# Finer Vector-engine scan stages, with the next group's first pieces scanned inside the list compaction

A Trainium2 kernel in raw Bass, reviewed for correctness before it was run.

## The reference

~~~python
import numpy as np
import jax
import jax.numpy as jnp
def _softmax(x, axis=-1):
    return jax.nn.softmax(x, axis=axis)
def _gelu(x):
    return jax.nn.gelu(x, approximate=True)
def _silu(x):
    return jax.nn.silu(x)
def _sigmoid(x):
    return jax.nn.sigmoid(x)
def _layernorm(x, axis=-1, eps=1e-05):
    m = jnp.mean(x, axis=axis, keepdims=True)
    v = jnp.var(x, axis=axis, keepdims=True)
    return (x - m) / jnp.sqrt(v + eps)
def _scatter_add(tgt, idx, src, axis=0):
    return tgt.at[idx].add(src)
def _segment_sum(src, seg, n):
    return jax.ops.segment_sum(src, seg, n)
kernel_name = 'mk_adj_resnorm_d2_adj_r2_2f37e4'
def setup_inputs(seed: int=0):
    np.random.seed(seed)
    _w = jnp.asarray
    def _rec_inputs():
        import jax
        import jax.numpy as jnp
        _gk = jax.random.key(seed)
        x = -0.001003 + 1 * jax.random.normal(jax.random.fold_in(_gk, 1), (6144, 128), jnp.float32)
        _w = (1.0 + jnp.arange(6144, dtype=jnp.float32)) ** (-0.5)
        _w = _w / _w.mean()
        _pij = jnp.clip(0.000325521 * _w[:, None] * _w[None, :], 0.0, 1.0)
        _a = jax.random.uniform(jax.random.fold_in(_gk, 2), (6144, 6144)) < _pij
        adj = _a.astype(jnp.int32)
        return (x, adj)
    x, adj = _rec_inputs()
    def _L0_gnn_setup():
        import jax, jax.numpy as jnp
        import numpy as np
        M = 6144
        N = 6144
        D = 128
        TEMPERATURE = 0.07
        NEG_PAD = jnp.float32(-2 ** 32 + 1)
        key = jax.random.key(seed)
        k1, k2, k3, k4 = jax.random.split(key, 4)
        xx_anchor = jax.random.normal(k1, (M, D), dtype=jnp.float32)
        inp = jax.random.normal(k2, (N, D), dtype=jnp.float32)
        adj = (jax.random.uniform(k3, (M, N)) < 0.002).astype(jnp.int32)
        limit = jnp.sqrt(6.0 / (D + D)).astype(jnp.float32)
        weight = jax.random.uniform(k4, (D, D), minval=-limit, maxval=limit, dtype=jnp.float32)
        return {'xx_anchor': xx_anchor, 'input': inp, 'adj': adj, 'weight': weight}
    _L0_gnn_all = _L0_gnn_setup()
    _L0_gnn_in = {k: v for k, v in _L0_gnn_all.items() if k in ('input', 'weight')}
    del _L0_gnn_all
    def _L1_gnn_setup():
        import jax, jax.numpy as jnp
        import numpy as np
        NEG_INF = -9000000000000000.0
        LEAKY_SLOPE = 0.01
        key = jax.random.key(seed)
        k1, k2, k3, k4 = jax.random.split(key, 4)
        N, F = (4096, 128)
        inp = jax.random.normal(k1, (N, F), dtype=jnp.float32)
        adj = jax.random.randint(k2, (N, N), 0, 2, dtype=jnp.int32)
        gain = 1.414
        limW = gain * np.sqrt(6.0 / (F + F))
        W = jax.random.uniform(k3, (F, F), minval=-limW, maxval=limW, dtype=jnp.float32)
        lima = gain * np.sqrt(6.0 / (2 * F + 1))
        a = jax.random.uniform(k4, (2 * F, 1), minval=-lima, maxval=lima, dtype=jnp.float32)
        return {'input': inp, 'adj': adj, 'W': W, 'a': a}
    _L1_gnn_all = _L1_gnn_setup()
    _L1_gnn_in = {k: v for k, v in _L1_gnn_all.items() if k in ('W', 'a')}
    del _L1_gnn_all
    return {'x': x, 'adj': adj, 'L0_gnn_input': _L0_gnn_in['input'], 'L0_gnn_weight': _L0_gnn_in['weight'], 'L1_gnn_W': _L1_gnn_in['W'], 'L1_gnn_a': _L1_gnn_in['a']}
def reference(x, adj, L0_gnn_input, L0_gnn_weight, L1_gnn_W, L1_gnn_a):
    import jax
    import jax.numpy as jnp
    def _L0_gnn_ref(xx_anchor, input, adj, weight):
        import jax, jax.numpy as jnp
        import numpy as np
        M = 6144
        N = 6144
        D = 128
        TEMPERATURE = 0.07
        NEG_PAD = jnp.float32(-2 ** 32 + 1)
        anchor_adj = jnp.einsum('md,de,ne->mn', xx_anchor, weight, input)
        scores = jnp.where(adj > 0, anchor_adj, NEG_PAD)
        atten = jax.nn.softmax(scores / TEMPERATURE, axis=1)
        return atten @ input
    def _L1_gnn_ref(input, adj, W, a):
        import jax, jax.numpy as jnp
        import numpy as np
        NEG_INF = -9000000000000000.0
        LEAKY_SLOPE = 0.01
        F_ = W.shape[0]
        h = input @ W
        a1, a2 = (a[:F_, 0], a[F_:, 0])
        s1 = h @ a1
        s2 = h @ a2
        e = jax.nn.leaky_relu(s1[:, None] + s2[None, :], negative_slope=LEAKY_SLOPE)
        masked = jnp.where(adj > 0, e, jnp.float32(NEG_INF))
        attention = jax.nn.softmax(masked, axis=1)
        return attention @ h
    x = _layernorm(x + _L0_gnn_ref(x, L0_gnn_input, adj, L0_gnn_weight), axis=-1)
    x = _layernorm(x + _L1_gnn_ref(x, adj, L1_gnn_W, L1_gnn_a), axis=-1)
    return x
_drawn_inputs = setup_inputs
def setup_inputs(seed=0):
    import zlib
    import numpy as np
    out = dict(_drawn_inputs(seed))
    spreads = {}
    factors = {}
    for name, (base, spread) in spreads.items():
        noise = np.random.default_rng([zlib.crc32(name.encode()), seed]).standard_normal(out[name].shape)
        drawn = base * np.exp(spread * noise) if base else spread * noise
        out[name] = jnp.asarray(drawn.astype(out[name].dtype))
    for name, factor in factors.items():
        out[name] = (out[name] * factor).astype(out[name].dtype)
    return out
~~~

## The kernel before

This version passed the check below.

Parts that the change does not touch are left out, as marked.

~~~python
from contextlib import ExitStack, contextmanager
import concourse.bass as bass
from concourse import mybir
P = 128
U = 3
W = 2 * U
SUB = 3
G = SUB * P
PIECES = 12
AHEAD = 3
RING = 3
V_STAGES = ((0, 2), (2, 6), (6, 9))
A_STAGES = ((9, 10), (10, 11), (11, 12))
V_PIECES = V_STAGES[-1][-1]
A_PIECES = PIECES - V_PIECES
TEMPERATURE = 0.07
SLOPE = 0.01
EPS = 1e-5
BIG = 2.0 ** 60
LEAST = -3.0e38
ALU = mybir.AluOpType
ACT = mybir.ActivationFunctionType
AX = mybir.AxisListType
F32 = mybir.dt.float32
BF16 = mybir.dt.bfloat16
I32 = mybir.dt.int32
U32 = mybir.dt.uint32
def graph_attention_kernel(nc, x, xT, adjT, feat, w0, w1, w1T, a, x1_dram, table, masks, out):
    N, D = feat.shape
    NG = N // G
    C = N // P
    PC = C // PIECES
    PER_RING = V_PIECES // RING
    TURNS = C // U
    DEN = D
    COLT, COLTS = D + 1, D + 2
    HW = D + 3
    ROWT = D + 3
    WX = D + 4
    PADROW = NG * N
    LOC = C + 2
    scan_src = adjT[0:NG * N, :].rearrange("(g p c) i -> g p c i", c=C, p=P)
    x_rows = x.rearrange("(g s p) d -> g p s d", s=SUB, p=P)
    x1_rows = x1_dram.rearrange("(g s p) d -> g p s d", s=SUB, p=P)
    out_rows = out.rearrange("(g s p) d -> g p s d", s=SUB, p=P)
    table_rows = table.rearrange("(g s p) d -> g p s d", s=SUB, p=P)
    xT_groups = xT.rearrange("d (g i) -> g d i", i=G)
    with ExitStack() as ctx:
        def sb(name, shape, dt=F32):
            return ctx.enter_context(nc.sbuf_tensor(name, shape, dt))
        def pb(name, shape, dt=F32):
            return ctx.enter_context(nc.psum_tensor(name, shape, dt))
        def sem(name):
            return ctx.enter_context(nc.semaphore(name))
        ident = sb("ident", [P, P])
        before = sb("before", [P, P])
        shift = sb("shift", [P, P])
        steps = sb("steps", [P, P])
        ones = sb("ones", [P, P])
        mask_w = sb("mask_w", [P, P], BF16)
# ... lines 61 to 97 left out
        V = sb("V", [P, C * HW])
        F = sb("F", [P, C * G], BF16)
        S = sb("S", [P, C * G])
# ... lines 101 to 104 left out
        M = sb("M", [P, G])
# ... lines 106 to 199 left out
        def steps_of(eng, g):
# ... lines 201 to 203 left out
            hi = eng.value_load(bounds[0:1, bass.ds(g + at + 1, 1)], min_val=1, max_val=NG * TURNS)
            with eng.Fori(lo, hi) as j:
                yield j, nc.s_assert_within(
                    turn + (j - lo) * (W // U), 0, NG * TURNS - 1,
# ... lines 208 to 210 left out
        def listed(eng, k, before_layer):
            at = k if before_layer is None else nc.s_assert_within(
                k - before_layer, 0, NG * TURNS - 1, skip_runtime_bounds_check_because="layer 1 repeats layer 0's turns")
            return eng.snap(nc.s_assert_within(
# ... lines 215 to 218 left out
        def _(sp):
            def scan(g):
                for n in range(V_PIECES):
                    sp.wait_ge(s_piece_v, g * V_PIECES + n + 1)
# ... lines 223 to 225 left out
            def small(layer, g):
                if layer == 1:
                    sp.wait_ge(s_small, 32 * NG + 16 * g)
                elif not isinstance(g, int) or g > 0:
                    sp.wait_ge(s_small, 32 * g)
                apart(sp)
# ... lines 232 to 234 left out
                if layer == 0:
                    sp.dma_start(xT_sb[:, at], xT_groups[bass.ds(g, 1), :, :].rearrange("g d i -> (g d) i")
                                 ).then_inc(s_small, 16)
                rows = x_rows if layer == 0 else x1_rows
                sp.dma_start(xres[:, at].rearrange("p (s d) -> p s d", s=SUB),
                             rows[bass.ds(g, 1), :, :, :].rearrange("g p s d -> (g p) s d")).then_inc(s_small, 16)
            scan(0)
            sp.dma_start(w0_sb[:, :], w0).then_inc(s_load, 16)
            sp.dma_start(w1x[:, 0:D], w1).then_inc(s_load, 16)
# ... lines 244 to 246 left out
            small(0, 0)
            for g in range(1, AHEAD):
                scan(g)
            with sp.Fori(0, NG - AHEAD) as g:
                small(0, sp.snap(g + 1))
                scan(sp.snap(g + AHEAD))
            for g in range(NG - AHEAD + 1, NG):
                small(0, g)
            sp.wait_ge(s_st, 32 * NG + 32)
            total = sp.value_load(bounds[0:1, NG:NG + 1], min_val=1, max_val=NG * TURNS)
            with sp.Fori(0, NG) as g:
                lo, hi = rounds(sp, 1, g)
                with sp.Fori(lo, hi) as k:
                    sp.wait_ge(s_pv, k * U + U)
                    sp.wait_ge(s_mst, k * 16 + 16)
# ... lines 262 to 268 left out
        def _(pool):
# ... lines 270 to 273 left out
            nc.gpsimd.memset(hrow[:, :, DEN:DEN + 1], 1.0)
            nc.gpsimd.iota(iota_s[:, :], [[1, U * P]], base=0, channel_multiplier=0, allow_small_or_imprecise_dtypes=True)
            nc.gpsimd.iota(iota_turn[:, :], [[P * U, TURNS]], base=0, channel_multiplier=0,
                           allow_small_or_imprecise_dtypes=True)
            nc.gpsimd.iota(place_i[:, :], [[P, W]], base=0, channel_multiplier=1)
            nc.gpsimd.memset(group_row[:, :], float(-PADROW))
# ... lines 280 to 286 left out
            def fetch(layer, k, total):
                at = listed(pool, k, total)
                for u in range(U):
# ... lines 290 to 295 left out
                    pool.indirect_dma_start(
                        out=st_feat[:, u, 0:(D if layer == 0 else HW)], out_offset=None,
                        in_=(feat if layer == 0 else table),
                        in_offset=bass.IndirectOffsetOnAxis(idx[:, u, 0:1].bitcast(U32), 0)).then_inc(s_gf[u], 16)
                    if layer == 0:
# ... lines 301 to 303 left out
            def feed(layer, k):
                slot = ring(pool, k)
                w = D if layer == 0 else HW
                for u in range(U):
                    pool.wait_ge(s_pv, k * U + u + 1)
# ... lines 309 to 316 left out
            pool.sem_inc(s_feed, U)
            with pool.Fori(0, NG) as g:
                pool.wait_ge(s_list, g + 1)
                apart(pool)
                lo, hi = rounds(pool, 0, g)
                with pool.Fori(lo, hi) as k:
                    fetch(0, k, None)
                    feed(0, k)
            pool.wait_ge(s_st, 32 * NG + 32)
            total = pool.value_load(bounds[0:1, NG:NG + 1], min_val=1, max_val=NG * TURNS)
            end = pool.value_load(bounds[0:1, 2 * NG + 1:2 * NG + 2], min_val=1, max_val=2 * NG * TURNS)
            with pool.Fori(total, end) as k:
                fetch(1, k, total)
                feed(1, k)
        @block.scalar
        def _(act):
# ... lines 333 to 339 left out
            def weights():
# ... lines 341 to 345 left out
                nc.scalar.mul(mean0[:, :], ps_X[:, 0:D], 1.0 / N).then_inc(s_meanc, 1)
            def scan(g, stage, load_next=True):
                if stage == 0:
                    act.wait_ge(s_occ_free, g + 1)
                for n in range(*A_STAGES[stage]):
                    done = g * A_PIECES + n - V_PIECES
                    act.wait_ge(s_scan_a, done * 16 + 16)
# ... lines 353 to 356 left out
                    if load_next:
                        act.wait_ge(s_occ_a, done + 1)
                        apart(act)
                        if n < PIECES - 1:
                            load_piece(g, n + 1)
                        else:
                            load_piece(g + 1, V_PIECES)
            def exponentials(lo, hi, scale):
                with act.Fori(lo, hi) as k:
                    slot = ring(act, k)
                    act.wait_ge(s_dif, k + 2)
# ... lines 368 to 371 left out
            def scores(g):
# ... lines 373 to 376 left out
                nc.scalar.copy(qT[:, :], ps_B[:, :]).then_inc(s_q, 1)
                with act.Fori(lo, hi) as k:
                    slot = ring(act, k)
                    at = listed(act, k, None)
# ... lines 381 to 411 left out
            def attend1(g):
                lo, hi = rounds(act, 1, g)
                act.wait_ge(s_mb, NG + g + 1)
                with act.Fori(lo, hi) as k:
                    slot = ring(act, k)
                    for u in range(U):
# ... lines 418 to 420 left out
                exponentials(lo, hi, 1.0)
            def attend0(g, scans, scores_next, last=False):
                if scans:
                    scan(g + AHEAD, 0)
                exponentials(*rounds(act, 0, g), 1.0 / TEMPERATURE)
                if scans:
                    scan(g + AHEAD, 1)
                if scores_next:
                    scores(g + 1)
                if scans:
                    scan(g + AHEAD, 2, load_next=not last)
                new_rows(g)
            for g in range(AHEAD):
                if g == AHEAD - 1:
                    weights()
                    scores(0)
                for stage in range(len(A_STAGES)):
                    scan(g, stage)
            with act.Fori(0, NG - AHEAD - 1) as g:
                attend0(g, True, True)
            attend0(NG - AHEAD - 1, True, True, last=True)
            with act.Fori(NG - AHEAD, NG - 1) as g:
                attend0(g, False, True)
            attend0(NG - 1, False, False)
            act.wait_ge(s_mean, 2)
            nc.scalar.copy(mean1[:, :], ps_X[:, 0:D]).then_inc(s_meanc, 1)
            with act.Fori(0, NG) as g:
                attend1(g)
            for g in range(NG):
# ... lines 450 to 454 left out
        def _(pe):
            pe.sem_inc(s_pv, C)
            pe.wait_ge(s_const, 1)
            def compact(g):
                pe.wait_ge(s_tot, g + 1)
                count = prefix[:, C - 1:C]
                nc.tensor.matmul(ps_L[:, 0:C], steps[:, :], prefix[:, :], start=True, stop=True)
                nc.tensor.matmul(ps_L[:, C:C + 1], shift[:, :], count, start=True, stop=True)
                nc.tensor.matmul(ps_L[:, C + 1:C + 2], before[:, :], count, start=True, stop=True)
                nc.tensor.matmul(ps_L[:, C + 2:C + 3], ones[:, :], count, start=True, stop=True).then_inc(s_off, 1)
                pe.wait_ge(s_bound, g + 1)
                apart(pe)
                with steps_of(pe, g) as (j, _):
                    pe.wait_ge(s_reach, j + 1)
                    for u in range(W):
                        last = nc.tensor.matmul(ps_L[:, 64 * (u + 1):64 * (u + 1) + LOC],
                                                reached[:, u * P:(u + 1) * P], local[:, :], start=True, stop=True)
                    last.then_inc(s_pick, 1)
            def transpose_maximum(gg):
# ... lines 474 to 477 left out
            def zero_sums(gg):
                pe.wait_ge(s_O_free, gg + 1)
                nc.tensor.matmul(ps_O[:, :, :].rearrange("p s d -> p (s d)"), zrow[:, 0:P], zrow[:, 0:SUB * (D + 1)],
                                 start=True, stop=False, skip_group_check=True)
            def broadcast(layer, gg):
                pe.wait_ge(s_diag, gg + 1)
                if layer == 1:
                    nc.tensor.matmul(ps_S[:, 0, 0:G], ones[:, :], diag_flat[:, :, :].rearrange("p s i -> p (s i)"),
                                     start=True, stop=True)
                nc.tensor.matmul(ps_B[:, :], ones[:, :], diag[:, :, :].rearrange("p s i -> p (s i)"),
                                 start=True, stop=True).then_inc(s_mb, 1)
            def sums(lo, hi):
                with pe.Fori(lo, hi) as k:
                    slot = ring(pe, k)
                    for u in range(U):
                        pe.wait_ge(s_p, k * U + u + 1)
                        for s in range(SUB):
                            last = nc.tensor.matmul(ps_O[:, s, :], prob[:, u, s * P:(s + 1) * P],
                                                    V[:, bass.ds((slot + u) * HW, D + 1)], start=False, stop=False,
                                                    skip_group_check=True)
                        last.then_inc(s_pv, 1)
                nc.tensor.matmul(ps_O[:, :, :].rearrange("p s d -> p (s d)"), zrow[:, 0:P], zrow[:, 0:SUB * (D + 1)],
                                 start=False, stop=True, skip_group_check=True).then_inc(s_O, 1)
            def scores(g):
                lo, hi = rounds(pe, 0, g)
                pe.wait_ge(s_dif, lo + 1)
                pe.wait_ge(s_small, 32 * g + 32)
                nc.tensor.matmul(ps_B[:, :], w0_sb[:, :], xT_sb[:, bass.ds((g % 2) * G, G)],
                                 start=True, stop=True).then_inc(s_pre, 1)
                pe.wait_ge(s_q, g + 1)
                apart(pe)
                with pe.Fori(lo, hi) as k:
                    pe.wait_ge(s_kst, k + 1)
                    for u in range(U):
# ... lines 512 to 515 left out
                    for u in range(U):
                        nc.tensor.matmul(ps_S[:, u, 0:G], kT[:, u, :], qT[:, :], start=True, stop=False)
                        last = nc.tensor.matmul(ps_S[:, u, 0:G], mask_w[:, :], fill[:, u, :], start=False, stop=True)
                    last.then_inc(s_raw, 1)
            def new_rows(g):
# ... lines 521 to 525 left out
                for s in range(SUB):
                    last = nc.tensor.matmul(ps_X[:, s * WX:(s + 1) * WX], xnT[:, s * P:(s + 1) * P], w1x[:, :],
                                            start=(s == 0), stop=True, skip_group_check=True)
                last.then_inc(s_h, 1)
            def attend0(g, compacts, scores_next):
                zero_sums(g)
                broadcast(0, g)
                sums(*rounds(pe, 0, g))
                if scores_next:
                    scores(g + 1)
                if scores_next:
                    transpose_maximum(g + 1)
                if compacts:
                    compact(g + AHEAD)
                new_rows(g)
            def attend1(g):
                transpose_maximum(g + NG)
                broadcast(1, g + NG)
                zero_sums(g + NG)
                sums(*rounds(pe, 1, g))
            pe.wait_ge(s_vconst, 1)
            for g in range(AHEAD - 1):
                compact(g)
            pe.wait_ge(s_load, 64)
            nc.tensor.matmul(ps_X[:, 0:2], w1T_sb[:, :], a_sb[:, :], start=True, stop=True).then_inc(s_wx, 1)
            pe.wait_ge(s_w1x, 1)
            pe.wait_ge(s_feat, 16)
            for c in range(C):
                last = nc.tensor.matmul(ps_X[:, 0:D], ones[:, :], feat_all[:, c * D:(c + 1) * D],
                                        start=(c == 0), stop=(c == C - 1))
            last.then_inc(s_mean, 1)
            pe.wait_ge(s_meanc, 1)
            scores(0)
            transpose_maximum(0)
            compact(AHEAD - 1)
            with pe.Fori(0, NG - AHEAD) as g:
                attend0(g, True, True)
            with pe.Fori(NG - AHEAD, NG - 1) as g:
                attend0(g, False, True)
            attend0(NG - 1, False, False)
            pe.wait_ge(s_hc, NG)
            pe.wait_ge(s_xmean, 1)
            nc.tensor.matmul(ps_X[:, 0:D], diag[:, 0, :], w1x[:, 0:D], start=True, stop=True).then_inc(s_mean, 1)
            with pe.Fori(0, NG) as g:
                attend1(g)
        @block.vector
        def _(dve):
            dve.sem_inc(s_piece_v, RING)
            dve.sem_inc(s_occ_free, 1)
            dve.sem_inc(s_small_free, 2)
            dve.sem_inc(s_O_free, 1)
            dve.sem_inc(s_dif, 1)
            nc.vector.memset(turn_sum[:, :], 0.0)
            nc.vector.memset(bounds[:, :], 0)
            nc.vector.memset(w1x[:, DEN:DEN + 1], 0.0)
            dve.wait_ge(s_const, 1)
            nc.vector.tensor_tensor(steps[:, :], ident[:, :], shift[:, :], ALU.subtract)
            nc.vector.tensor_scalar(mask_w[:, :], ident[:, :], -1.0, None, ALU.mult).then_inc(s_vconst, 1)
            def scan(g, stage):
                for n in range(*V_STAGES[stage]):
                    dve.wait_ge(s_scan[n % RING], (g * PER_RING + n // RING) * 16 + 16)
                    nc.vector.tensor_reduce(occ[:, n * PC:(n + 1) * PC], scan_buf[:, n % RING, :, :],
                                            AX.X, ALU.max).then_inc(s_piece_v, 1)
            def compact(g):
                dve.drain()
                dve.wait_ge(s_occ_a, g * A_PIECES + A_PIECES)
                nc.vector.tensor_scalar(present[:, :], occ[:, :], 0.0, None, ALU.is_gt).then_inc(s_occ_free, 1)
                dve.drain()
                nc.vector.tensor_tensor_scan(prefix[:, :], onesC[:, :], present[:, :], 0.0, ALU.mult, ALU.add
                                             ).then_inc(s_tot, 1)
                nc.vector.tensor_copy(place[:, :], place0[:, :])
                dve.wait_ge(s_off, g + 1)
                nc.vector.tensor_copy(offs[:, :], ps_L[:, C + 1:C + 3])
                nc.vector.tensor_copy(local[:, 0:C], ps_L[:, 0:C])
                nc.vector.tensor_copy(local[:, C + 1:C + 2], ps_L[:, C:C + 1])
                dve.drain()
                nc.vector.tensor_scalar(turn_flags[:, :], iota_turn[:, :], offs[0:1, 1:2], None, ALU.is_lt)
                nc.vector.tensor_copy(first[:, :], offs[:, 0:1])
                dve.drain()
                nc.vector.tensor_reduce(turn_n[:, 0:1], turn_flags[:, :], AX.X, ALU.add)
                nc.vector.tensor_reduce(turn_n[:, 1:2],
                                        turn_flags[:, :].rearrange("o (j t) -> o t j", t=W // U)[:, 0:1, :],
                                        AX.X, ALU.add)
                dve.drain()
                nc.vector.scalar_tensor_tensor(out=turn_sum[:, :], in0=turn_n[:, :], scalar=1.0,
                                               in1=turn_sum[:, :], op0=ALU.max, op1=ALU.add)
                dve.drain()
                nc.vector.tensor_copy(bounds[0:1, bass.ds(g + 1, 1)], turn_sum[:, 0:1])
                nc.vector.tensor_copy(bounds[0:1, bass.ds(g + 1 + 2 * (NG + 1), 1)], turn_sum[:, 1:2]
                                      ).then_inc(s_bound, 1)
                dve.wait_ge(s_bound, g + 1)
                apart(dve)
                with steps_of(dve, g) as (j, turn):
                    at = dve.snap(turn * U)
                    nc.vector.tensor_scalar(reached[:, 0:U * P], iota_s[:, :], first[:, 0:1], None, ALU.is_ge)
                    nc.vector.tensor_scalar(reached[:, U * P:W * P], iota_s[:, :], float(U * P), first[:, 0:1],
                                            ALU.add, ALU.is_ge).then_inc(s_reach, 1)
                    nc.vector.tensor_scalar(real[:, :], place[:, :], offs[:, 1:2], None, ALU.is_lt)
                    nc.vector.tensor_scalar(first[:, :], first[:, :], float(-W * P), None, ALU.add)
                    dve.wait_ge(s_pick, j + 1)
                    pick = ps_L[:, 64:64 * (W + 1)].rearrange("p (u w) -> p u w", u=W)
                    nc.vector.tensor_tensor(rank[:, :], place[:, :], pick[:, :, C + 1:C + 2].rearrange("p u o -> p (u o)"),
                                            ALU.subtract)
                    dve.drain()
                    nc.vector.tensor_tensor(ahead[:, :, :], pick[:, :, 0:C],
                                            rank[:, :].unsqueeze(2).to_broadcast([P, W, C]), ALU.is_le)
                    nc.vector.tensor_scalar(place[:, :], place[:, :], float(W * P), None, ALU.add)
                    dve.drain()
                    nc.vector.tensor_reduce(ccol[:, :], ahead[:, :, :], AX.X, ALU.add)
                    dve.drain()
                    nc.vector.scalar_tensor_tensor(out=jcol[:, :], in0=pick[:, :, C:C + 1].rearrange("p u o -> p (u o)"),
                                                   scalar=float(C), in1=ccol[:, :], op0=ALU.mult, op1=ALU.add)
                    dve.drain()
                    nc.vector.scalar_tensor_tensor(out=mrow[:, :], in0=jcol[:, :], scalar=group_row[:, 0:1],
                                                   in1=real[:, :], op0=ALU.add, op1=ALU.mult)
                    nc.vector.tensor_scalar(lists[:, bass.ds(at, W), 0], jcol[:, :], float(N - 1), None, ALU.min)
                    dve.drain()
                    nc.vector.tensor_scalar(lists[:, bass.ds(at, W), 1], mrow[:, :], float(PADROW), None, ALU.add)
                dve.drain()
                nc.vector.tensor_scalar(group_row[:, :], group_row[:, :], float(N), None, ALU.add
                                        ).then_inc(s_list, 1)
            def rsqrt(n):
                dve.drain()
                nc.vector.tensor_scalar(half[:, 0:n], var[:, 0:n].bitcast(I32), 1, None, ALU.logical_shift_right)
                dve.drain()
                nc.vector.tensor_scalar(rstd[:, 0:n].bitcast(I32), half[:, 0:n], -1.0, float(0x5F3759DF),
                                        ALU.mult, ALU.add)
                for _ in range(3):
                    dve.drain()
                    nc.vector.tensor_tensor(rsq[:, 0:n], rstd[:, 0:n], rstd[:, 0:n], ALU.mult)
                    dve.drain()
                    nc.vector.scalar_tensor_tensor(out=rsq[:, 0:n], in0=rsq[:, 0:n], scalar=-0.5, in1=var[:, 0:n],
                                                   op0=ALU.mult, op1=ALU.mult)
                    dve.drain()
                    nc.vector.scalar_tensor_tensor(out=rstd[:, 0:n], in0=rsq[:, 0:n], scalar=1.5, in1=rstd[:, 0:n],
                                                   op0=ALU.add, op1=ALU.mult)
                dve.drain()
            def diagonal(target, col):
                return nc.vector.tensor_tensor(target[:, :, :], ident[:, :].unsqueeze(1).to_broadcast([P, SUB, P]),
                                               col.unsqueeze(2).to_broadcast([P, SUB, P]), ALU.mult)
            def attended(layer, g, target):
                dve.wait_ge(s_O, g + layer * NG + 1)
                nc.vector.tensor_scalar(rden[:, :], ps_O[:, :, DEN:DEN + 1].rearrange("p s o -> p (s o)"), 0.5, None,
                                        ALU.max)
                dve.drain()
                nc.vector.reciprocal(rden[:, :], rden[:, :])
                dve.drain()
                nc.vector.tensor_tensor(rdf[:, :], rden[:, :], full[:, bass.ds((g % 2) * SUB, SUB)], ALU.mult)
                dve.drain()
                if layer == 0:
                    dve.wait_ge(s_small, 32 * g + 32)
                else:
                    dve.wait_ge(s_small, 32 * NG + 16 * g + 16)
                    dve.wait_ge(s_meanc, 2)
                for s in range(SUB):
                    last = nc.vector.scalar_tensor_tensor(out=y[:, s, :], in0=ps_O[:, s, 0:D], scalar=rdf[:, s:s + 1],
                                                          in1=xres[:, bass.ds((g % 2) * G + s * D, D)],
                                                          op0=ALU.mult, op1=ALU.add)
                last.then_inc(s_small_free, 1)
                dve.drain()
                for s in range(SUB):
                    last = nc.vector.scalar_tensor_tensor(out=target(s), in0=(mean0 if layer == 0 else mean1)[:, :],
                                                          scalar=empty[:, bass.ds((g % 2) * SUB + s, 1)], in1=y[:, s, :],
                                                          op0=ALU.mult, op1=ALU.add)
                last.then_inc(s_O_free, 1)
                dve.drain()
                for s in range(SUB):
                    nc.vector.bn_stats(stats[:, s, :], target(s))
                dve.drain()
                for s in range(SUB):
                    nc.vector.bn_aggr(mv[:, s, :], stats[:, s, :])
                dve.drain()
            def maximum_ready():
                dve.drain()
                nc.vector.tensor_copy(mcol[:, 0:1], M[:, 0:1]).then_inc(s_max, 1)
            def row_maximum(layer, g):
                dve.wait_ge(s_mT, g + layer * NG + 1)
                nc.vector.tensor_reduce(mcol[:, :], ps_B[:, :].rearrange("p (s q) -> p s q", s=SUB), AX.X,
                                        ALU.max if layer == 0 else ALU.min)
                dve.drain()
            def greatest_scores(g):
                lo, hi = rounds(dve, 0, g)
                nc.vector.memset(M[:, :], LEAST)
                with dve.Fori(lo, hi) as k:
                    slot = ring(dve, k)
                    for u in range(U):
                        dve.drain()
                        if u == 0:
                            dve.wait_ge(s_sc, k + 1)
                        nc.vector.tensor_tensor(M[:, :], M[:, :], S[:, bass.ds((slot + u) * G, G)], ALU.max)
                maximum_ready()
            def attend0(g, scans, scores_next):
                row_maximum(0, g)
                diagonal(diag, mcol[:, :]).then_inc(s_diag, 1)
                nc.vector.tensor_scalar(empty[:, bass.ds((g % 2) * SUB, SUB)], mcol[:, :], -BIG / 2, None, ALU.is_lt)
                nc.vector.tensor_scalar(full[:, bass.ds((g % 2) * SUB, SUB)], mcol[:, :], -BIG / 2, None, ALU.is_ge)
                if scans:
                    scan(g + AHEAD, 0)
                lo, hi = rounds(dve, 0, g)
                dve.wait_ge(s_mb, g + 1)
                apart(dve)
                with dve.Fori(lo, hi) as k:
                    turn = S[:, bass.ds(ring(dve, k) * G, U * G)].rearrange("p (u i) -> p u i", u=U)
                    nc.vector.tensor_tensor(turn, turn, ps_B[:, :].unsqueeze(1).to_broadcast([P, U, G]), ALU.subtract
                                            ).then_inc(s_dif, 1)
                if scans:
                    scan(g + AHEAD, 1)
                attended(0, g, lambda s: y[:, s, :])
                nc.vector.tensor_scalar(var[:, 0:SUB], mv[:, :, 1:2].rearrange("p s o -> p (s o)"), EPS, None, ALU.add)
                rsqrt(SUB)
                dve.wait_ge(s_st, 32 * g + 32)
                for s in range(SUB):
                    last = nc.vector.tensor_scalar(xn[:, s, :], y[:, s, :], mv[:, s, 0:1], rstd[:, s:s + 1],
                                                   ALU.subtract, ALU.mult)
                last.then_inc(s_xn, 1)
                if scans:
                    scan(g + AHEAD, 2)
                if scores_next:
                    greatest_scores(g + 1)
                if scans:
                    compact(g + AHEAD)
            def greatest_terms(g):
                lo, hi = rounds(dve, 1, g)
                nc.vector.memset(M[:, :], -LEAST)
                with dve.Fori(lo, hi) as k:
                    slot = ring(dve, k)
                    for u in range(U):
                        dve.drain()
                        if u == 0:
                            dve.wait_ge(s_mst, k * 16 + 32)
                            dve.wait_ge(s_feed, k * U + 2 * U)
                        nc.vector.scalar_tensor_tensor(out=M[:, :], in0=F[:, bass.ds((slot + u) * G, G)],
                                                       scalar=V[:, bass.ds((slot + u) * HW + COLT, 1)],
                                                       in1=M[:, :], op0=ALU.subtract, op1=ALU.min)
                maximum_ready()
            def row_terms(g):
                mine = bass.ds((g % 2) * SUB, SUB)
                row_maximum(1, g)
                s1 = s1col[:, bass.ds(g * SUB, SUB)]
                nc.vector.tensor_tensor(mrow_t[:, :], s1, mcol[:, :], ALU.subtract)
                nc.vector.tensor_scalar(empty[:, mine], mcol[:, :], BIG / 2, None, ALU.is_gt)
                nc.vector.tensor_scalar(full[:, mine], mcol[:, :], BIG / 2, None, ALU.is_le)
                dve.drain()
                nc.vector.scalar_tensor_tensor(out=mrow_t[:, :], in0=mrow_t[:, :], scalar=SLOPE, in1=mrow_t[:, :],
                                               op0=ALU.mult, op1=ALU.max)
                dve.drain()
                nc.vector.tensor_tensor(rterm[:, 0, :], s1, mrow_t[:, :], ALU.subtract)
                nc.vector.scalar_tensor_tensor(out=rterm[:, 1, :], in0=s1, scalar=SLOPE, in1=mrow_t[:, :],
                                               op0=ALU.mult, op1=ALU.subtract)
                dve.drain()
                diagonal(diag_flat, rterm[:, 1, :])
                diagonal(diag, rterm[:, 0, :]).then_inc(s_diag, 1)
            def exponents1(g):
                lo, hi = rounds(dve, 1, g)
                dve.wait_ge(s_mb, g + NG + 1)
                apart(dve)
                with dve.Fori(lo, hi) as k:
                    slot = ring(dve, k)
                    dve.wait_ge(s_sc, k + 1)
                    for u in range(U):
                        at = bass.ds((slot + u) * G, G)
                        nc.vector.scalar_tensor_tensor(out=S[:, at], in0=ps_B[:, :],
                                                       scalar=V[:, bass.ds((slot + u) * HW + COLT, 1)],
                                                       in1=S[:, at], op0=ALU.add, op1=ALU.max)
                    dve.drain()
                    turn = bass.ds(slot * G, U * G)
                    nc.vector.tensor_tensor(S[:, turn], S[:, turn], F[:, turn], ALU.subtract).then_inc(s_dif, 1)
            def new_rows1(g):
                attended(1, g, lambda s: y_all[:, bass.ds(g * G + s * D, D)])
                nc.vector.tensor_copy(mvs[:, bass.ds(g * SUB, SUB), :], mv[:, :, :])
            nc.vector.tensor_copy(place0[:, :], place_i[:, :])
            dve.drain()
            for g in range(AHEAD):
                for stage in range(len(V_STAGES)):
                    scan(g, stage)
                if g == AHEAD - 1:
                    greatest_scores(0)
                compact(g)
            with dve.Fori(0, NG - AHEAD) as g:
                attend0(g, True, True)
            with dve.Fori(NG - AHEAD, NG - 1) as g:
                attend0(g, False, True)
            nc.vector.tensor_scalar(bounds[0:1, NG + 1:2 * NG + 2], bounds[0:1, 0:NG + 1], turn_sum[0:1, 0:1], None,
                                    ALU.add)
            attend0(NG - 1, False, False)
            dve.wait_ge(s_xTc, NG)
            nc.vector.tensor_reduce(xmean[:, :], xsum[:, :], AX.X, ALU.add)
            dve.drain()
            nc.vector.tensor_scalar(diag[:, 0, :], ones[:, :], xmean[:, 0:1], 1.0 / N, ALU.mult, ALU.mult
                                    ).then_inc(s_xmean, 1)
            dve.wait_ge(s_meanc, 2)
            greatest_terms(0)
            row_terms(0)
            exponents1(0)
            with dve.Fori(1, NG) as g:
                greatest_terms(g)
                row_terms(g)
                new_rows1(g - 1)
                exponents1(g)
            new_rows1(NG - 1)
            dve.drain()
            nc.vector.tensor_scalar(var[:, :], mvs[:, :, 1:2].rearrange("p s o -> p (s o)"), EPS, None, ALU.add)
            rsqrt(NG * SUB)
            for g in range(NG):
                for s in range(SUB):
                    n = g * SUB + s
                    rows = y_all[:, n * D:(n + 1) * D]
                    last = nc.vector.tensor_scalar(rows, rows, mvs[:, n, 0:1], rstd[:, n:n + 1],
                                                   ALU.subtract, ALU.mult)
                last.then_inc(s_xn, 1)
def kernel(**inputs):
    import numpy as np
    import concourse.bacc as bacc
    from concourse import mybir as mb
    from concourse.bass_utils import run_bass_kernel_spmd
    x = np.ascontiguousarray(inputs["x"])
    adj = np.asarray(inputs["adj"])
    n, d = x.shape
    arrays = {
        "x": x,
        "xT": np.ascontiguousarray(x.T),
        "adjT": np.concatenate([adj.reshape(n // G, G, n).transpose(0, 2, 1).reshape(-1, G),
                                np.zeros((1, G), adj.dtype)]),
        "feat": np.ascontiguousarray(inputs["L0_gnn_input"]),
        "w0": np.ascontiguousarray(inputs["L0_gnn_weight"]),
        "w1": np.ascontiguousarray(inputs["L1_gnn_W"]),
        "w1T": np.ascontiguousarray(np.asarray(inputs["L1_gnn_W"]).T),
        "a": np.ascontiguousarray(np.asarray(inputs["L1_gnn_a"]).reshape(2, d).T),
    }
    nc = bacc.Bacc("TRN2", target_bir_lowering=False, num_devices=1)
    args = [nc.dram_tensor(f"in_{k}", v.shape, mb.dt.from_np(v.dtype), kind="ExternalInput").ap()
            for k, v in arrays.items()]
    x1_dram = nc.dram_tensor("x1_dram", (n, d), F32, kind="Internal").ap()
    table = nc.dram_tensor("table", (n, d + 3), F32, kind="Internal").ap()
    masks = nc.dram_tensor("masks", (n // G * (n // P // U), P, U, G), BF16, kind="Internal").ap()
    out = nc.dram_tensor("out_x", (n, d), F32, kind="ExternalOutput").ap()
# ... lines 862 to 865 left out
~~~

## The change

The Vector engine scans nine of the twelve adjacency pieces of each row group. During compaction it then sits idle while TensorE computes prefix offsets and while the turn bounds become visible. The change cuts the Vector share into five stages and runs pieces 0 and 1 of the following group inside `compact`, filling those two waits. The remaining three stages stay spread through `attend0`. The last compaction, which has no following group, is peeled out of the loop so that it skips the early scans.

~~~diff
--- before.py
+++ after.py
@@ -8,9 +8,9 @@
 G = SUB * P
 PIECES = 12
 AHEAD = 3
 RING = 3
-V_STAGES = ((0, 2), (2, 6), (6, 9))
+V_STAGES = ((0, 1), (1, 2), (2, 4), (4, 7), (7, 9))
 A_STAGES = ((9, 10), (10, 11), (11, 12))
 V_PIECES = V_STAGES[-1][-1]
 A_PIECES = PIECES - V_PIECES
 TEMPERATURE = 0.07
@@ -585,16 +585,18 @@
                 for n in range(*V_STAGES[stage]):
                     dve.wait_ge(s_scan[n % RING], (g * PER_RING + n // RING) * 16 + 16)
                     nc.vector.tensor_reduce(occ[:, n * PC:(n + 1) * PC], scan_buf[:, n % RING, :, :],
                                             AX.X, ALU.max).then_inc(s_piece_v, 1)
-            def compact(g):
+            def compact(g, scans=True):
                 dve.drain()
                 dve.wait_ge(s_occ_a, g * A_PIECES + A_PIECES)
                 nc.vector.tensor_scalar(present[:, :], occ[:, :], 0.0, None, ALU.is_gt).then_inc(s_occ_free, 1)
                 dve.drain()
                 nc.vector.tensor_tensor_scan(prefix[:, :], onesC[:, :], present[:, :], 0.0, ALU.mult, ALU.add
                                              ).then_inc(s_tot, 1)
                 nc.vector.tensor_copy(place[:, :], place0[:, :])
+                if scans:
+                    scan(g + 1, 0)
                 dve.wait_ge(s_off, g + 1)
                 nc.vector.tensor_copy(offs[:, :], ps_L[:, C + 1:C + 3])
                 nc.vector.tensor_copy(local[:, 0:C], ps_L[:, 0:C])
                 nc.vector.tensor_copy(local[:, C + 1:C + 2], ps_L[:, C:C + 1])
@@ -612,8 +614,10 @@
                 dve.drain()
                 nc.vector.tensor_copy(bounds[0:1, bass.ds(g + 1, 1)], turn_sum[:, 0:1])
                 nc.vector.tensor_copy(bounds[0:1, bass.ds(g + 1 + 2 * (NG + 1), 1)], turn_sum[:, 1:2]
                                       ).then_inc(s_bound, 1)
+                if scans:
+                    scan(g + 1, 1)
                 dve.wait_ge(s_bound, g + 1)
                 apart(dve)
                 with steps_of(dve, g) as (j, turn):
                     at = dve.snap(turn * U)
@@ -713,24 +717,24 @@
                         if u == 0:
                             dve.wait_ge(s_sc, k + 1)
                         nc.vector.tensor_tensor(M[:, :], M[:, :], S[:, bass.ds((slot + u) * G, G)], ALU.max)
                 maximum_ready()
-            def attend0(g, scans, scores_next):
+            def attend0(g, scans, scores_next, last=False):
                 row_maximum(0, g)
                 diagonal(diag, mcol[:, :]).then_inc(s_diag, 1)
                 nc.vector.tensor_scalar(empty[:, bass.ds((g % 2) * SUB, SUB)], mcol[:, :], -BIG / 2, None, ALU.is_lt)
                 nc.vector.tensor_scalar(full[:, bass.ds((g % 2) * SUB, SUB)], mcol[:, :], -BIG / 2, None, ALU.is_ge)
                 if scans:
-                    scan(g + AHEAD, 0)
+                    scan(g + AHEAD, 2)
                 lo, hi = rounds(dve, 0, g)
                 dve.wait_ge(s_mb, g + 1)
                 apart(dve)
                 with dve.Fori(lo, hi) as k:
                     turn = S[:, bass.ds(ring(dve, k) * G, U * G)].rearrange("p (u i) -> p u i", u=U)
                     nc.vector.tensor_tensor(turn, turn, ps_B[:, :].unsqueeze(1).to_broadcast([P, U, G]), ALU.subtract
                                             ).then_inc(s_dif, 1)
                 if scans:
-                    scan(g + AHEAD, 1)
+                    scan(g + AHEAD, 3)
                 attended(0, g, lambda s: y[:, s, :])
                 nc.vector.tensor_scalar(var[:, 0:SUB], mv[:, :, 1:2].rearrange("p s o -> p (s o)"), EPS, None, ALU.add)
                 rsqrt(SUB)
                 dve.wait_ge(s_st, 32 * g + 32)
@@ -738,13 +742,13 @@
                     last = nc.vector.tensor_scalar(xn[:, s, :], y[:, s, :], mv[:, s, 0:1], rstd[:, s:s + 1],
                                                    ALU.subtract, ALU.mult)
                 last.then_inc(s_xn, 1)
                 if scans:
-                    scan(g + AHEAD, 2)
+                    scan(g + AHEAD, 4)
                 if scores_next:
                     greatest_scores(g + 1)
                 if scans:
-                    compact(g + AHEAD)
+                    compact(g + AHEAD, not last)
             def greatest_terms(g):
                 lo, hi = rounds(dve, 1, g)
                 nc.vector.memset(M[:, :], -LEAST)
                 with dve.Fori(lo, hi) as k:
@@ -795,15 +799,16 @@
                 nc.vector.tensor_copy(mvs[:, bass.ds(g * SUB, SUB), :], mv[:, :, :])
             nc.vector.tensor_copy(place0[:, :], place_i[:, :])
             dve.drain()
             for g in range(AHEAD):
-                for stage in range(len(V_STAGES)):
+                for stage in range(0 if g == 0 else 2, len(V_STAGES)):
                     scan(g, stage)
                 if g == AHEAD - 1:
                     greatest_scores(0)
                 compact(g)
-            with dve.Fori(0, NG - AHEAD) as g:
+            with dve.Fori(0, NG - AHEAD - 1) as g:
                 attend0(g, True, True)
+            attend0(NG - AHEAD - 1, True, True, last=True)
             with dve.Fori(NG - AHEAD, NG - 1) as g:
                 attend0(g, False, True)
             nc.vector.tensor_scalar(bounds[0:1, NG + 1:2 * NG + 2], bounds[0:1, 0:NG + 1], turn_sum[0:1, 0:1], None,
                                     ALU.add)
~~~

## The check

The check is the build for the chip, then a run in the instruction-level simulator with its race detector on. The run must end, and the outputs must be finite and agree with the reference within bounds. The ways it can end:

A. it passes
B. a data race: two accesses to the same memory (SBUF, PSUM or DRAM) that nothing orders, a PSUM bank conflict among them
C. a semaphore race: a wait that different increments can meet, or an increment or clear that is not ordered with a wait and can change what the wait sees
D. deadlock or hang: instructions wait on each other for ever, whether the build finds the cycle, the simulator stops, or the run times out
E. NaN or inf turns up in an output or on the way
F. wrong values: finite, but they differ from the reference by more than the check allows
G. a read of memory that was never written or still holds another tile's data, or an access out of bounds
H. the build refuses the kernel: no space, an operand or instruction that the hardware rules do not allow, or a check of the builder such as low-precision accumulation
I. the chip stops the program with an error

## The review, before the run

With N = 6144 and G = 384, NG = 16, C = 48 and PC = 4. `V_STAGES` still ends at 9, so `V_PIECES`, `A_PIECES` and `PER_RING` keep their values 9, 3 and 3.

**Coverage and order of pieces.** The stages cover 0, 1, 2–3, 4–6 and 7–8.
- Prologue: group 0 runs all five stages. `compact(0)` scans pieces 0 and 1 of group 1, then stages 2–4 follow. `compact(1)` does the same for group 2, and `compact(2)` for group 3.
- Loop: trips 0 to 11 scan the rest of groups 3 to 14. Their compactions begin groups 4 to 15.
- Peeled call: g = 12 finishes group 15 and calls `compact(15, False)`.

Every group is scanned once, in strictly increasing piece order. The ring waits `(g * PER_RING + n // RING) * 16 + 16` and the SP waits `g * V_PIECES + n + 1` therefore still match. There are 144 scan increments plus the initial 3.

**`occ` reused early (most exposed data hazard).** Group g+1's piece 0 overwrites `occ[:, 0:PC]` during `compact(g)`. The only reader of group g is `present = occ > 0`. A `dve.drain()` stands between that read and the `tensor_tensor_scan`, and the new scan comes after both. The next reader is `compact(g+1)`, which opens with a drain. ScalarE writes pieces 9–11, in disjoint columns, after `s_occ_free`. Safe.

**Deadlock (place of least trust).** `compact(g+3)` in `attend0(g)` now blocks on SP delivering group g+4.
- SP issues that in trip g+1, after `small(0, g+2)`. The wait lines of `small` are partly not shown.
- The natural reading is `s_small_free` at least g+3. It starts at 2 and `attended(0, g)` supplies increment g+1, earlier in the same `attend0(g)`.
- The visible `s_small` wait needs only completed earlier loads.
- Even a wait on `s_pre` through `scores(g+1)` would be met, because `greatest_scores(g+1)` precedes this compaction.
- Ring space: piece 0 of g+4 needs piece 6 of g+3 scanned, and piece 1 needs piece 7. Both were done by then, in stages 3 and 4.
- For `compact(2)`, SP needs `small(0, 1)`, which the initial credit of 2 allows.
- For `compact(14)`, SP trip 12 needs `attended(0, 11)`, which has already run.

**Handshakes with TensorE.** The first early scan follows the `s_tot` increment, and the second follows the `s_bound` increment. TensorE can therefore proceed during both. No increment that TensorE or SP needs in order to release these scans sits behind them. ScalarE's third scan stage, which `compact` awaits through `s_occ_a`, does not depend on the new scans.

**`scan_buf` reuse.** Each reduce still releases its slot with `s_piece_v`. SP may load pieces 3 and 4 sooner, but only into released slots. Each ring semaphore has one DMA in flight.

**Compaction operands.** `offs`, `local`, `first`, `bounds` and `turn_sum` keep their drains and waits. The early scans touch only `scan_buf` and `occ`. `ps_L` is still read only after `s_off`, so no PSUM access pair changes.

**Peeled iteration.** `attend0(12, ..., last=True)` uses Python integers. The helpers were already called with integers: `compact` and `greatest_scores` in the prologue, and `attend0` for NG-1. The bounds index for g = 15 is at most 50, within three rows of 17 entries. TensorE keeps 13 loop trips, matching 12 plus 1 here. In the two later calls `scans` is false, so the default `last` does not matter.

**Build and numerics.** The new wait adds one affine register value, (g+4)·48+16, of a form already used. No new tile, dtype or instruction kind appears, and the arithmetic is unchanged.

Chances: A 90%, B 2%, C 1%, D 4%, E 0%, F 1%, G 0.5%, H 1.3%, I 0.2%.
Forecast: A.

## The result

The version deadlocked.

~~~text
DeadlockException: Deadlock detected!
simulate(): machine quiescent with 6 timeline(s) still parked — deadlock:
  core 0 I-3031: parked on SemWait { wait: SyncWait { sync_type: semaphore, id: 112, ant_name: Some("s_scan2"), wait_mode: sem_ge_reg, wait_value: None, wait_reg: Some("DVE_tmp_3028") }, receive_overhead_ns: 7 }
  core 0 I-371: parked on SemWait { wait: SyncWait { sync_type: semaphore, id: 122, ant_name: Some("s_list"), wait_mode: sem_ge_reg, wait_value: None, wait_reg: Some("Pool_tmp_368") }, receive_overhead_ns: 8 }
  core 0 I-4631: parked on SemWait { wait: SyncWait { sync_type: semaphore, id: 113, ant_name: Some("s_piece_v"), wait_mode: sem_ge_reg, wait_value: None, wait_reg: Some("SP_tmp_163") }, receive_overhead_ns: 0 }
  core 0 I-4692: parked on SemWait { wait: SyncWait { sync_type: semaphore, id: 145, ant_name: Some("s_dif"), wait_mode: sem_ge_reg, wait_value: None, wait_reg: Some("Activation_tmp_891") }, receive_overhead_ns: 4 }
  core 0 I-4793: parked on SemWait { wait: SyncWait { sync_type: semaphore, id: 146, ant_name: Some("s_p"), wait_mode: sem_ge_reg, wait_value: None, wait_reg: Some("PE_tmp_2015") }, receive_overhead_ns: 12 }
  core 0 I-4862: parked on DeviceAcquire { device: Engine { engine: DVE, component: WAIT_STAGE }, role: OTHER, parts: DeviceParts { mask: 65535, mode: 0 } }
  Core 0: DVE waits for SP, SP waits for DVE.
  The program has branches, so an instruction said to be still to come may never run.
  Core 0: DVE is stuck at I-3031 (TensorReduce, kernel.py:587): s_scan2 (Sem112) is 240 and must be >= 256. SP I-178 (DMACopy, kernel.py:223) adds 16 on each pass of its loop, and SP is stuck in that loop at I-4631; 2 more instructions would add to it.
  Core 0: SP is stuck at I-4631 (FusedRegOps, just before kernel.py:223): s_piece_v (Sem113) is 46 and must be >= 47. DVE I-3031 (TensorReduce, kernel.py:587) adds 1 on each pass of its loop, and DVE is stuck in that loop at I-3031; 13 more instructions would add to it.
  Core 0: PE is stuck at I-4793 (FusedRegOps, just before kernel.py:495): s_p (Sem146) is 27 and must be >= 28. ACT I-909 (Activation, kernel.py:370) adds 1 on each pass of its loop, and ACT is stuck in that loop at I-4692; 14 more instructions would add to it.
  Core 0: PL is stuck at I-371 (EventSemaphore, just before kernel.py:196): s_list (Sem122) is 5 and must be >= 6. DVE I-3379 (TensorScalarPtr, kernel.py:649) adds 1 on each pass of its loop, and DVE is stuck in that loop at I-3031; 1 more instruction would add to it.
[cut]
~~~

## The repair

A later version passed the same check. Against the failing version:

~~~diff
--- before.py
+++ after.py
@@ -712,19 +712,19 @@
                 nc.vector.memset(M[:, :], LEAST)
                 with dve.Fori(lo, hi) as k:
                     slot = ring(dve, k)
                     for u in range(U):
                         dve.drain()
                         if u == 0:
                             dve.wait_ge(s_sc, k + 1)
                         nc.vector.tensor_tensor(M[:, :], M[:, :], S[:, bass.ds((slot + u) * G, G)], ALU.max)
                 maximum_ready()
-            def attend0(g, scans, scores_next, last=False):
+            def attend0(g, scans, scores_next, final=False):
                 row_maximum(0, g)
                 diagonal(diag, mcol[:, :]).then_inc(s_diag, 1)
                 nc.vector.tensor_scalar(empty[:, bass.ds((g % 2) * SUB, SUB)], mcol[:, :], -BIG / 2, None, ALU.is_lt)
                 nc.vector.tensor_scalar(full[:, bass.ds((g % 2) * SUB, SUB)], mcol[:, :], -BIG / 2, None, ALU.is_ge)
                 if scans:
                     scan(g + AHEAD, 2)
                 lo, hi = rounds(dve, 0, g)
                 dve.wait_ge(s_mb, g + 1)
                 apart(dve)
@@ -741,19 +741,19 @@
                 for s in range(SUB):
                     last = nc.vector.tensor_scalar(xn[:, s, :], y[:, s, :], mv[:, s, 0:1], rstd[:, s:s + 1],
                                                    ALU.subtract, ALU.mult)
                 last.then_inc(s_xn, 1)
                 if scans:
                     scan(g + AHEAD, 4)
                 if scores_next:
                     greatest_scores(g + 1)
                 if scans:
-                    compact(g + AHEAD, not last)
+                    compact(g + AHEAD, not final)
             def greatest_terms(g):
                 lo, hi = rounds(dve, 1, g)
                 nc.vector.memset(M[:, :], -LEAST)
                 with dve.Fori(lo, hi) as k:
                     slot = ring(dve, k)
                     for u in range(U):
                         dve.drain()
                         if u == 0:
                             dve.wait_ge(s_mst, k * 16 + 32)
@@ -801,19 +801,19 @@
             dve.drain()
             for g in range(AHEAD):
                 for stage in range(0 if g == 0 else 2, len(V_STAGES)):
                     scan(g, stage)
                 if g == AHEAD - 1:
                     greatest_scores(0)
                 compact(g)
             with dve.Fori(0, NG - AHEAD - 1) as g:
                 attend0(g, True, True)
-            attend0(NG - AHEAD - 1, True, True, last=True)
+            attend0(NG - AHEAD - 1, True, True, final=True)
             with dve.Fori(NG - AHEAD, NG - 1) as g:
                 attend0(g, False, True)
             nc.vector.tensor_scalar(bounds[0:1, NG + 1:2 * NG + 2], bounds[0:1, 0:NG + 1], turn_sum[0:1, 0:1], None,
                                     ALU.add)
             attend0(NG - 1, False, False)
             dve.wait_ge(s_xTc, NG)
             nc.vector.tensor_reduce(xmean[:, :], xsum[:, :], AX.X, ALU.add)
             dve.drain()
             nc.vector.tensor_scalar(diag[:, 0, :], ones[:, :], xmean[:, 0:1], 1.0 / N, ALU.mult, ALU.mult
~~~

## Which parts matter

Each of these was run through the same check:

- the repair without its part at lines 750 to 750 (from `compact(g + AHEAD, not last)`) of the failing version: deadlocked, as before

## Why

**The fault.** `attend0` on the Vector engine takes a parameter `last=False`, but its body rebinds the same name. The loop over `s` runs `last = nc.vector.tensor_scalar(xn[:, s, :], ...)`, and then `last.then_inc(s_xn, 1)` uses the result. A few lines later `compact(g + AHEAD, not last)` reads the name again. By then it holds an instruction object, which behaves as true, so `not last` is False in every call. The body of `dve.Fori` is traced once, so this one value holds for all its trips.

As a result, no `compact` called from `attend0` scans pieces 0 and 1 of the next group. `attend0` itself starts at `scan(g + AHEAD, 2)`, which begins at piece 2. Only the prologue compactions, which use the default `scans=True`, do the early scans. Groups 0 to 3 are therefore complete, and each later group loses two pieces.

**The arithmetic.**
- Groups 0 to 3 give 36 scans. With the initial credit of 3, `s_piece_v` is 39 after trip 0.
- In trip 1, group 4 gets pieces 2 to 8 only, which is 7 scans. `s_piece_v` becomes 46 instead of 48. The waits are still met because the ring credit of 3 has merely shrunk to 1. `compact(4)` then skips group 5's first two pieces.
- In trip 2, Vector reaches `scan(5, 2)`. Piece 2 waits on `s_scan[2]` for (5·3 + 0)·16 + 16 = 256. The loads so far are 12 for groups 0 to 3 and 3 for group 4, so the value is 15·16 = 240.
- SP, in code order, issues piece 0 of group 5, which needs 46. It then waits for 5·9 + 1 + 1 = 47 before piece 1. Piece 2's load comes after that wait.

These are the tool's numbers: `s_scan2` 240 against 256, and `s_piece_v` 46 against 47. Vector waits for SP's later load, and SP waits for a scan that Vector skipped. With the early scans in place, `s_piece_v` would be 3 + 45 + 2 = 50 at this point.

The other parked engines follow from this. The stuck scan stands before the subtraction that raises `s_dif`, so ScalarE stops in `exponentials`. TensorE then lacks `s_p`. `compact(5)` is never reached, so `s_list` stays at 5 and GpSimd waits for 6.

Had the waits not stuck, the lists would also have been wrong. Group 4's `occ[:, 0:2 * PC]` still held group 3's values when `compact(4)` read it.

**The repair.** It renames the parameter to `final`, so `compact(g + AHEAD, not final)` sees the caller's flag. This is a cure: the skipped scans are emitted again, and the increments match the waits. The run without the changed `compact` line deadlocked as before, so that line decides. The new signature and the `final=True` keyword only supply the name it reads. Renaming the inner variable instead should do the same (not run).

The stage split, the placing of the scans in `compact` and, but for its keyword's name, the peeled call are unchanged by the repair, so they are not the fault.

**Not settled.** The instruction class is not printed, so its truth value is inferred from the counts.

## On a chip

Yes, it would hang: the emitted program has SP and the Vector engine each waiting on a semaphore that only the other's later instruction raises, and nothing in that depends on the simulator. This rests on the code's counts and on the Trainium skill's "Debugging Trainium Hangs", which lists unsatisfiable semaphore waits as a cause of hangs; no chip run is shown.

## The review in hindsight

The step that went wrong is "Loop: trips 0 to 11 scan the rest of groups 3 to 14. Their compactions begin groups 4 to 15." It assumed that `not last` at the `compact` call still meant the argument. The total "144 scan increments plus the initial 3" rests on the same assumption. The program as emitted would, if every wait passed, give 36 for groups 0 to 3 plus 12 groups of 7, which is 120.

The diff showed the fault. Its last hunk inside the body of `attend0` prints `last = nc.vector.tensor_scalar(xn[:, s, :], ...)` and `last.then_inc(s_xn, 1)` as context, a few lines above `compact(g + AHEAD, not last)`. The loop around the assignment stands in the kernel before the change. Following the new parameter from the signature to its use would have crossed that assignment.

The review did discuss the flag, in "the default `last` does not matter", but looked only at its value at the call sites. It rightly named deadlock as the place of least trust. However, it examined SP's `small` waits and the ring space with the intended scans taken as emitted, and so gave D only 4%.

## What to carry to other kernels

When a change adds a parameter to an existing function, search the body for other assignments to that name between the signature and the use. This kernel uses `last` throughout for the final instruction of a loop, and here the rebound flag raised no error at build. When work moves from one function to another under a flag, count the semaphore increments from the value the flag has at the point of use. A deficit smaller than the ring's credit can stay hidden at first: here the first short group passed and the second one stuck.
